# A change to a kernel

A Trainium2 kernel in raw Bass. Each change is traced through the code before it is run; then its result is given, and at the end why.

## The inputs

From the reference program:

~~~python
kernel_name = 'mk_lm_tower_d1_tok_ids1024_r4_90a37d'
~~~

The reference program's inputs, by name, type and shape:

~~~text
x: int32 [4, 2048]
L0_tok_weight: float32 [8000, 256]
L0_attn_Wd_q_w: float32 [256, 128]
L0_attn_Wd_q_b: float32 [128]
L0_attn_Wu_q_w: float32 [128, 256]
L0_attn_Wu_q_b: float32 [256]
L0_attn_Wq_r_w: float32 [128, 256]
L0_attn_Wq_r_b: float32 [256]
L0_attn_Wk_r_w: float32 [256, 256]
L0_attn_Wk_r_b: float32 [256]
L0_attn_Wd_kv_w: float32 [256, 128]
L0_attn_Wd_kv_b: float32 [128]
L0_attn_Wu_k_w: float32 [128, 256]
L0_attn_Wu_k_b: float32 [256]
L0_attn_Wu_v_w: float32 [128, 256]
L0_attn_Wu_v_b: float32 [256]
L0_attn_Wo_w: float32 [256, 256]
L0_attn_Wo_b: float32 [256]
L0_ffn_w_router: float32 [256, 32]
L0_ffn_w_gate: float32 [32, 256, 256]
L0_ffn_w_up: float32 [32, 256, 256]
L0_ffn_w_down: float32 [32, 256, 256]
~~~

## The kernel

This version passes the check below. Parts that the changes do not touch are left out, as marked.

~~~python
from contextlib import ExitStack
import numpy as np
import concourse.bass as bass
from concourse import mybir
F32 = mybir.dt.float32
F32R = mybir.dt.float32r
BF16 = mybir.dt.bfloat16
I32 = mybir.dt.int32
ACT = mybir.ActivationFunctionType
ALU = mybir.AluOpType
AX = mybir.AxisListType
P = 128
BATCH, SEQ, DM = 4, 2048, 256
# ... lines 14 to 22 left out
CH = 512
CT = CH // P
CPB = SEQ // CH
NCH = T // CH
KD = DM // P
PARTS = 3
HALVES = 2
SROWS = 3 * HD
MROWS = SROWS + PARTS
BASE = P // 2
QUAD = 4
QUADS = BATCH * HEADS // QUAD
VW = 2 * HD
ROW = 2 * DM + 4
GATE_COL = 2 * DM
# ... lines 38 to 43 left out
    def sem(name):
        taken.append(nc.alloc_semaphore(name))
        return taken[-1]
    ctx.callback(clear)
    return sem
def phase_a(nc, dram, out):
    with ExitStack() as ctx:
        def sb(name, shape, dt=F32):
            return ctx.enter_context(nc.sbuf_tensor(name, shape, dt))
        sem = semaphores(nc, ctx)
# ... lines 54 to 59 left out
        w_uk = sb("w_uk", [LATENT, DM])
        w_kr = sb("w_kr", [P, KD, DM])
        w_uv = sb("w_uv", [LATENT, DM])
        b_cols = sb("b_cols", [P, 10])
        b_v = sb("b_v", [P, DM])
        ids = sb("ids", [P, 4, CT], I32)
        emb = sb("emb", [P, 4, CT, DM])
        stats = sb("stats", [P, 4, CT, 6])
        mv = sb("mv", [P, 4, CT, 2])
        var_eps = sb("var_eps", [P, 4, CT])
# ... lines 70 to 75 stand in the diff
        terms = sb("terms", [P, 2, 4, CH])
# ... lines 77 to 80 left out
        ps_t = ctx.enter_context(nc.psum_tensor("ps_t", [P, KD, CH], F32))
        ps_l = ctx.enter_context(nc.psum_tensor("ps_l", [P, 2, CH], F32))
# ... lines 83 to 88 left out
        half_set = sem("half_set")
        ones_set = sem("ones_set")
# ... lines 91 to 97 stand in the diff
        lat_ps = sem("lat_ps")
# ... lines 99 to 113 left out
        def after(b, k, n=1):
            return b * (CPB * n) + (k + 1) * n
        def uses(b, k, n, ring=2):
            return b * (CPB // ring * n) + (k // ring) * n
        with nc.Block() as block:
            @block.sync
            def _(sp):
# ... lines 121 to 132 left out
                def chunk(b, k, last):
                    par = k % 2
                    if not last:
                        sp.wait_ge(rows_in[k], b * (16 * CT) + 16 * CT)
                        nxt = dram["ids"][bass.ds(b * CPB + (k + 4), 1)].rearrange("a p t -> (a p) t")
# ... lines 138 to 163 left out
            def _(pool):
                def gather(b, k):
                    for t in range(CT):
                        pool.indirect_dma_start(
                            emb[:, k, t, :], None, dram["table"],
                            bass.IndirectOffsetOnAxis(ap=ids[:, k, t:t + 1], axis=0)).then_inc(rows_in[k], 16)
# ... lines 170 to 180 stand in the diff
                root(0, 0)
# ... lines 182 to 184 left out
                root(0, 1)
                def chunk(b, k, last):
                    ahead = None if last and k + 3 >= CPB else (b, k + 3) if k + 3 < CPB else (b + 1, k + 3 - CPB)
                    if ahead:
                        pool.wait_ge(norm_ok, b * (CPB * CT) + k * CT)
# ... lines 190 to 193 left out
                    pool.tensor_tensor(sums[:, 0, 0, :], terms[:, 0, 0, :], terms[:, 0, 1, :], ALU.subtract).then_inc(sums_ok[0], 1)
                    pool.tensor_tensor(sums[:, 0, 1, :], terms[:, 0, 2, :], terms[:, 0, 3, :], ALU.add).then_inc(sums_ok[0], 1)
# ... lines 196 to 205 stand in the diff
                for k in range(CPB):
                    chunk(BATCH - 1, k, True)
            @block.tensor
            def _(pe):
                def transpose(b, k):
                    pe.wait_ge(norm_ok, after(b, k, CT))
                    pe.wait_ge(nt_ok, b * CPB + k)
                    for t in range(CT):
                        for d in range(KD):
                            last = pe.transpose(ps_t[:, d, t * P:(t + 1) * P], normed[:, t, d * P:(d + 1) * P], ident[:])
                    last.then_inc(trans_ok, 1)
# ... lines 217 to 223 left out
                def rotary(b, k, x):
# ... lines 225 to 229 left out
                    for eo in range(2):
                        cols = slice(eo * P, (eo + 1) * P)
# ... lines 232 to 254 left out
                def chunk(b, k, last):
                    more = not (last and k == CPB - 1)
                    nxt = (b, k + 1) if k + 1 < CPB else (b + 1, 0)
# ... lines 258 to 273 left out
            def _(act):
                def copy_nt(b, k):
                    act.wait_ge(trans_ok, after(b, k))
                    act.activation(normed_t[:, k % 2], ps_t[:], ACT.Copy).then_inc(nt_ok, 1)
                def copy_lat(b, k):
                    for x in range(2):
# ... lines 280 to 286 stand in the diff
                    act.wait_ge(full_ok[x], after(b, k, 2))
                    act.wait_ge(parts_out[k % 2], uses(b, k, STORES * 16))
                    act.activation(parts[:, k % 2, x, 0].bitcast(F32R), full[:, x], ACT.Copy).then_inc(high_ok[x], 1)
                def chunk(b, k, last):
                    more = not (last and k == CPB - 1)
                    nxt = (b, k + 1) if k + 1 < CPB else (b + 1, 0)
                    if more:
                        copy_nt(*nxt)
                    split(b, k, 0)
# ... lines 296 to 301 stand in the diff
                for k in range(CPB):
                    chunk(BATCH - 1, k, True)
            @block.vector
            def _(dve):
                def row_stats(b, k):
                    dve.wait_ge(rows_in[k], b * (16 * CT) + 16 * CT)
                    for t in range(CT):
                        dve.bn_stats(stats[:, k, t, :], emb[:, k, t, :]).then_inc(stats_raw, 1)
# ... lines 310 to 321 stand in the diff
                    if x == 0:
                        dve.wait_ge(sums_ok[0], b * (CPB * 2) + k * 2)
                    for n, (eo, tab) in enumerate(((0, cos_sb), (1, sin_sb), (1, cos_sb), (0, sin_sb))):
                        dve.scalar_tensor_tensor(terms[:, x, n, :], ps_r[:, eo, :], b_cols[:, 2 + 4 * x + eo:3 + 4 * x + eo],
                                                 tab[:, pos], ALU.add, ALU.mult).then_inc(terms_ok[x], 1)
# ... lines 327 to 332 left out
                                                 sums[:, x, eo, :], ALU.add, ALU.add).then_inc(full_ok[x], 1)
# ... lines 334 to 340 stand in the diff
                dve.wait_ge(const_in, 16 * NCONST)
                dve.wait_ge(tables_in, 32)
# ... lines 343 to 350 stand in the diff
                        dve.wait_ge(val_ps, after(b, k, 2) - (1 - h))
# ... lines 352 to 355 left out
                    if ahead:
                        row_stats(*ahead)
                        dve.wait_ge(stats_raw, after(*ahead, CT))
# ... lines 359 to 371 left out
def phase_b(nc, dram, out):
# ... lines 373 to 380 left out
    MAXIMA = GROUPS * 2
    MAX_UNIT = HP * QT * KC
    STEPS = QUADS // 2
    LEAD = MAX_UNIT + 10
    LAG = 2
    BANKS = 3
    RING = 16
    SLOTS_PV = RING // QUAD
    TURN = 13
    def places(last):
# ... lines 391 to 398 left out
        for place, (kind, i) in enumerate(order):
            bank = place % BANKS
# ... lines 401 to 411 left out
        def sb(name, shape, dt=F32):
            return ctx.enter_context(nc.sbuf_tensor(name, shape, dt))
        sem = semaphores(nc, ctx)
# ... lines 415 to 576 left out
                def normalise(step, lu):
                    pool.wait_ge(recip_in[lu % 2], step * (UNITS // 2 * 16) + (lu // 2) * 16 + 16)
                    pool.wait_ge(heads_out_done[lu % 2], step * (UNITS // 2 * 16) + (lu // 2) * 16)
                    pool.tensor_tensor(heads_out[:, lu % 2, :], weighted[:, lu % 2, :], recip_rows[:, lu % 2, :], ALU.mult).then_inc(heads_ok, 1)
# ... lines 581 to 760 left out
EXPERT_RING = 4
class ExpertWeights:
    def __init__(self, nc, ctx):
        shape = [P, EXPERT_RING, 2 * KD, FF]
        self.gate = ctx.enter_context(nc.sbuf_tensor("w_gate", shape, F32))
        self.up = ctx.enter_context(nc.sbuf_tensor("w_up", shape, F32))
        self.down = ctx.enter_context(nc.sbuf_tensor("w_down", [P, EXPERT_RING, 2 * FF // P, DM], F32))
        sem = semaphores(nc, ctx)
# ... lines 769 to 776 left out
def phase_c(nc, dram, out, experts):
    NCONST = 6
    FAR = float(1 << 20)
    with ExitStack() as ctx:
        def sb(name, shape, dt=F32):
            return ctx.enter_context(nc.sbuf_tensor(name, shape, dt))
        sem = semaphores(nc, ctx)
        ident = sb("ident_c", [P, P])
        tri_f = sb("tri_f", [P, P])
        earlier = sb("earlier", [P, P], BF16)
        all_ones = sb("all_ones", [P, P], BF16)
        w_o = sb("w_o", [P, KD, DM])
# ... lines 789 to 795 stand in the diff
        resid = sb("resid", [P, 2, CT, DM])
        stats = sb("stats_c", [P, CT, 6])
        mv = sb("mv_c", [P, 2, CT, 2])
        var_eps = sb("var_eps_c", [P, 2, CT])
# ... lines 800 to 805 stand in the diff
        is_top = sb("is_top", [P, 2, CT, EXPERTS])
# ... lines 807 to 815 left out
        place = sb("place", [P, 2, CT])
# ... lines 817 to 819 left out
        ps_p = ctx.enter_context(nc.psum_tensor("ps_p", [P, 2, CH], F32))
        ps_t = ctx.enter_context(nc.psum_tensor("ps_tc", [P, KD, CH], F32))
        ps_l = ctx.enter_context(nc.psum_tensor("ps_lc", [P, CT, EXPERTS], F32))
        ps_c = ctx.enter_context(nc.psum_tensor("ps_c", [P, 16, EXPERTS], F32))
        const_in = sem("const_in_c")
        cleared = sem("cleared")
# ... lines 826 to 832 stand in the diff
        proj_ps = sem("proj_ps")
        resid_ok = sem("resid_ok")
# ... lines 835 to 841 stand in the diff
        trans_ok = sem("trans_ok_c")
# ... lines 843 to 861 left out
        scattered = [sem(f"scattered{i}") for i in range(CPB)]
        rows_out = [sem(f"rows_out{i}") for i in range(CPB)]
        def after(b, k, n=1):
# ... lines 865 to 872 stand in the diff
            with eng.Fori(0, BATCH - 1) as b:
                for k in range(CPB):
                    chunk(b, k, False)
            for k in range(CPB):
                chunk(BATCH - 1, k, True)
        with nc.Block() as block:
            @block.sync
            def _(sp):
# ... lines 881 to 887 stand in the diff
                def load_tokens(b, k):
                    sp.dma_start(token_no[:, k], dram["tokens"][bass.ds(b * CPB + k, 1)].rearrange("a p t -> (a p) t")).then_inc(token_in[k], 16)
                for dst, src in ((ident, dram["ident"]), (tri_f, dram["tri"]), (b_o, dram["b_o"].to_broadcast([P, DM])),
                                 (w_o, dram["w_o"].rearrange("(k p) n -> p k n", p=P)),
# ... lines 892 to 913 stand in the diff
                    if not (last and k + 3 >= CPB):
                        if not (isinstance(b, int) and b == 0 and k == 0):
                            sp.wait_ge(token_ok, before(b, k))
                        load_tokens(*nxt(b, k, 3))
                    if last and k < EXPERT_RING:
                        experts.load(sp, dram, 0, k)
                loops(sp, chunk)
                for k in range(CPB):
                    sp.wait_ge(rows_out[k], BATCH * 16)
                    sp.wait_ge(scattered[k], BATCH * CT * 16)
            @block.gpsimd
# ... lines 925 to 955 stand in the diff
                        pool.indirect_dma_start(
                            dram["slot_rows"], bass.IndirectOffsetOnAxis(ap=slot[:, k, t:t + 1], axis=0),
                            rows[:, k, t, :], None, bounds_check=SLOTS - 1, oob_is_err=False).then_inc(scattered[k], 16)
                loops(pool, chunk)
# ... lines 960 to 971 stand in the diff
                def transpose(b, k):
                    pe.wait_ge(norm_ok, after(b, k, CT))
                    pe.wait_ge(trans_ok, before(b, k))
                    for t in range(CT):
                        for d in range(KD):
                            mm = pe.transpose(ps_t[:, d, t * P:(t + 1) * P], rows[:, k, t, d * P:(d + 1) * P], ident[:])
                    mm.then_inc(trans_ps, 1)
                def logits(b, k):
                    pe.wait_ge(trans_ok, after(b, k))
                    pe.wait_ge(below_ok, before(b, k))
                    for t in range(CT):
                        for d in range(KD):
                            mm = pe.matmul(ps_l[:, t, :], rows_t[:, k % 2, d, t * P:(t + 1) * P], w_router[:, d, :],
                                           start=d == 0, stop=d == KD - 1)
                    mm.then_inc(logits_ps, 1)
                def count(b, k):
                    pe.wait_ge(onehot_ok, after(b, k))
                    pe.wait_ge(carry_ok, before(b, k))
                    for t in range(CT + 1):
                        for u in range(t):
                            mm = pe.matmul(ps_c[:, t, :], all_ones[:], onehot[:, k % 2, u, :], start=u == 0, stop=t == CT and u == CT - 1)
                        if t < CT:
                            pe.matmul(ps_c[:, t, :], earlier[:], onehot[:, k % 2, t, :], start=t == 0, stop=True)
                    mm.then_inc(count_ps, 1)
                pe.wait_ge(const_in, 16 * NCONST)
# ... lines 997 to 1022 stand in the diff
                def wide(ap):
                    return ap.rearrange("p (t a) -> p t a", a=1).to_broadcast([P, CT, EXPERTS])
                def residual(b, k):
                    dve.wait_ge(bias_ok, after(b, k))
                    for h in range(2):
                        dve.wait_ge(proj_ps, after(b, k, 2) - (1 - h))
                        dve.tensor_tensor(resid[:, k % 2, 2 * h:2 * h + 2, :], ps_p[:, h, :].rearrange("p (t n) -> p t n", t=2),
                                          emb_bias[:, k % 2, 2 * h:2 * h + 2, :], ALU.add).then_inc(resid_ok, 1)
                def row_stats(b, k):
                    dve.wait_ge(resid_ok, after(b, k, 2))
                    for t in range(CT):
                        dve.bn_stats(stats[:, t, :], resid[:, k % 2, t, :]).then_inc(stats_raw, 1)
# ... lines 1035 to 1047 stand in the diff
                def top_logit(b, k):
                    dve.wait_ge(logits_ps, after(b, k))
                    dve.tensor_reduce(top[:, k % 2], ps_l[:], AX.X, ALU.max).then_inc(top_ok, 1)
                def compare(b, k):
                    dve.wait_ge(top_ok, after(b, k))
                    dve.tensor_tensor(is_top[:, k % 2], ps_l[:], wide(top[:, k % 2]), ALU.is_equal).then_inc(is_top_ok, 1)
                    dve.tensor_tensor(below_top[:, k % 2], ps_l[:], wide(top[:, k % 2]), ALU.subtract).then_inc(below_ok, 1)
                def mark(b, k):
                    dve.wait_ge(is_top_ok, after(b, k))
                    dve.scalar_tensor_tensor(marked[:, k % 2], is_top[:, k % 2], -4.0 * EXPERTS, expert_no[:], ALU.mult, ALU.add).then_inc(marked_ok, 1)
                def choose(b, k):
                    dve.wait_ge(marked_ok, after(b, k))
                    dve.tensor_reduce(choice[:, k % 2], marked[:, k % 2], AX.X, ALU.min).then_inc(choice_ok, 1)
                def one_hot(b, k):
                    dve.wait_ge(choice_ok, after(b, k))
                    dve.tensor_tensor(onehot[:, k % 2], marked[:, k % 2], wide(choice[:, k % 2]), ALU.is_equal).then_inc(onehot_ok, 1)
                def gate(b, k):
                    dve.wait_ge(exp_ok, after(b, k))
                    dve.tensor_reduce(exp_sum[:, k % 2], expd[:, k % 2], AX.X, ALU.add).then_inc(sum_ok, 1)
                    dve.wait_ge(token_in[k], b * 16 + 16)
                    dve.wait_ge(scattered[k], b * (16 * CT))
                    dve.tensor_copy(rows[:, k, :, TOKEN_COL], token_no[:, k]).then_inc(token_ok, 1)
                    dve.wait_ge(sum_ok, after(b, k))
                    dve.reciprocal(rows[:, k, :, GATE_COL:GATE_COL + 1], exp_sum[:, k % 2].rearrange("p (t a) -> p t a", a=1)).then_inc(gate_ok, 1)
# ... lines 1072 to 1079 left out
                def slots(b, k):
                    dve.wait_ge(own_ok, after(b, k))
                    dve.tensor_reduce(place[:, k % 2], own_place[:, k % 2], AX.X, ALU.add).then_inc(place_ok, 1)
                    dve.wait_ge(place_ok, after(b, k))
                    dve.scalar_tensor_tensor(slot_near[:, k % 2], choice[:, k % 2], float(CAP), place[:, k % 2], ALU.mult, ALU.add).then_inc(near_ok, 1)
                    dve.tensor_scalar(over[:, k % 2], place[:, k % 2], float(CAP), FAR, ALU.is_ge, ALU.mult).then_inc(over_ok, 1)
                    dve.wait_ge(over_ok, after(b, k))
                    dve.wait_ge(scattered[k], b * (16 * CT))
                    dve.scalar_tensor_tensor(slot[:, k], slot_near[:, k % 2], 5.0 * EXPERTS * CAP, over[:, k % 2], ALU.add, ALU.add).then_inc(slot_ok, 1)
                dve.memset(all_ones[:], 1.0).then_inc(masks_ok, 1)
# ... lines 1090 to 1127 stand in the diff
    RING = EXPERT_RING
    STEPS = PAIRS_E // RING
    PS = 2 * CAP
    NB = PS // P
    HALF = P // 2
    assert PS % P == 0
    with ExitStack() as ctx:
        def sb(name, shape, dt=F32):
            return ctx.enter_context(nc.sbuf_tensor(name, shape, dt))
        sem = semaphores(nc, ctx)
        ident = sb("ident_d", [P, P])
        w_gate, w_up, w_down = experts.gate, experts.up, experts.down
        tokens = sb("tokens_d", [P, RING, NB], I32)
        rows = sb("rows_d", [P, RING, NB, ROW])
        rows_t = sb("rows_td", [P, 2, KD, PS])
        silu = sb("silu", [P, 2, 2, CAP])
        hidden = sb("hidden", [P, 2, 2, 2, CAP])
        result = sb("result", [P, 2, NB, DM])
        ps_t = [ctx.enter_context(nc.psum_tensor(f"ps_td{i}", [P, KD, 2 * P], F32)) for i in range(2)]
# ... lines 1147 to 1155 stand in the diff
        trans_ps = sem("trans_ps_d")
        trans_ok = sem("trans_ok_d")
# ... lines 1158 to 1161 left out
        down_ps = sem("down_ps")
        result_ok = [sem("result_ok0"), sem("result_ok1")]
        scattered = [sem("scattered_d0"), sem("scattered_d1")]
        NT = -(-NB // 2)
        def after(s, k, n=1):
            return s * (RING * n) + (k + 1) * n
        def before(s, k, n=1):
# ... lines 1169 to 1180 stand in the diff
                def load_rows(s, k):
                    src = dram["slot_rows"][bass.ds(s * (RING * PS) + k * PS, PS)].rearrange("(p b) r -> p b r", b=NB)
                    sp.dma_start(rows[:, k], src).then_inc(rows_in[k], 16)
                sp.dma_start(ident[:], dram["ident"]).then_inc(const_in, 16)
                for k in range(RING):
                    load_rows(0, k)
                def pair(s, k, last):
                    if last:
                        return
                    sp.wait_ge(down_ps, after(s, k, NB))
                    experts.load(sp, dram, s + 1, k)
# ... lines 1192 to 1198 stand in the diff
            def _(pool):
                def pair(s, k, last):
                    for i in range(NB):
                        n = NB * k + i
# ... lines 1203 to 1219 stand in the diff
                    pe.wait_ge(rows_in[k], s * 16 + 16)
                    for i in range(NB):
                        b = NT * k + i // 2
                        if i % 2 == 0 and not (isinstance(s, int) and s == 0 and b < 2):
                            pe.wait_ge(trans_ok, s * (RING * NT) + b - 1)
                        for d in range(KD):
                            mm = pe.transpose(ps_t[b % 2][:, d, i % 2 * P:(i % 2 + 1) * P], rows[:, k, i, d * P:(d + 1) * P], ident[:])
                        if i % 2 or i == NB - 1:
                            mm.then_inc(trans_ps, 1)
                def gate_up(s, k, e):
                    for bank, w, done, free in ((ps_g, w_gate, gate_ps, silu_ok), (ps_u, w_up, up_ps, hidden_ok)):
                        for m in range(2):
                            pe.wait_ge(free, s * (4 * RING) + 4 * k + 2 * e)
                            for d in range(KD):
                                by_half = rows_t[:, k % 2, d, :].rearrange("p (b e c) -> p b e c", e=2, c=HALF)
                                mm = pe.matmul(bank[m][:, 0:CAP], w[:, k, KD * e + d, m * P:(m + 1) * P],
# ... lines 1236 to 1243 stand in the diff
                            mm = pe.matmul(ps_y[n % 2][e * HALF:(e + 1) * HALF, 0:DM], hidden[:, k % 2, e, f, i * HALF:(i + 1) * HALF],
                                           w_down[:, k, (FF // P) * e + f, :], start=f == 0, stop=f == FF // P - 1)
                    mm.then_inc(down_ps, 1)
                pe.wait_ge(const_in, 16)
                transpose(0, 0)
                def pair(s, k, last):
# ... lines 1250 to 1262 stand in the diff
                    for i in range(NT):
                        b = NT * k + i
                        cols = min(2 * P, PS - 2 * P * i)
                        act.wait_ge(trans_ps, s * (RING * NT) + b + 1)
                        act.activation(rows_t[:, k % 2, :, 2 * P * i:2 * P * i + cols], ps_t[b % 2][:, :, 0:cols], ACT.Copy).then_inc(trans_ok, 1)
                def silus(s, k, e):
                    for m in range(2):
                        act.wait_ge(gate_ps, s * (4 * RING) + 4 * k + 2 * e + m + 1)
                        act.wait_ge(hidden_ok, s * (4 * RING) + 4 * k + 2 * e)
# ... lines 1272 to 1282 stand in the diff
                    dve.wait_ge(rows_in[k], s * 16 + 16)
                    dve.wait_ge(scattered[k % 2], s * (RING // 2 * NB * 16) + (k // 2) * NB * 16)
                    dve.tensor_copy(tokens[:, k, :], rows[:, k, :, TOKEN_COL]).then_inc(tokens_ok, 1)
                def multiply(s, k, e):
                    for m in range(2):
                        dve.wait_ge(silu_ok, s * (4 * RING) + 4 * k + 2 * e + m + 1)
                        dve.wait_ge(up_ps, s * (4 * RING) + 4 * k + 2 * e + m + 1)
                        dve.tensor_tensor(hidden[:, k % 2, e, m, :], ps_u[m][:, 0:CAP], silu[:, e, m, :], ALU.mult).then_inc(hidden_ok, 1)
                def add(s, k, i):
                    n = NB * k + i
                    dve.wait_ge(down_ps, s * (RING * NB) + n + 1)
                    dve.scalar_tensor_tensor(result[:, k % 2, i, :], ps_y[n % 2][:, 0:DM], rows[:, k, i, GATE_COL:GATE_COL + 1],
                                             rows[:, k, i, DM:2 * DM], ALU.mult, ALU.add).then_inc(result_ok[n % 2], 1)
                def pair(s, k, last):
                    multiply(s, k, 0)
                    multiply(s, k, 1)
# ... lines 1299 to 1305 stand in the diff
    if "A" in phases:
# ... lines 1307 to 1315 left out
def tables():
    pos = np.arange(SEQ, dtype=np.float32)[:, None]
    pair = np.arange(DM // 2, dtype=np.float32)
# ... lines 1319 to 1321 left out
def laid_out(inputs):
# ... lines 1323 to 1326 left out
    cols = [a("Wd_q_b"), a("Wd_kv_b")]
# ... lines 1328 to 1341 left out
def program(nc, arrays, phases="ABCD"):
    dram = {}
    for name, array in arrays.items():
        dt = I32 if array.dtype == np.int32 else F32
        dram[name] = nc.dram_tensor(f"in_{name}", array.shape, dt, kind="ExternalInput").ap()
    dram["qk"] = [nc.dram_tensor(f"split_{x}", (BATCH * HEADS, PARTS, 2, HD // 2, SEQ), BF16, kind="Internal").ap() for x in "qk"]
    dram["vext"] = nc.dram_tensor("vext", (QUADS, SEQ, QUAD * VW), F32, kind="Internal").ap()
    dram["emb"] = nc.dram_tensor("emb_rows", (T, DM), F32, kind="Internal").ap()
    dram["att"] = nc.dram_tensor("att", (BATCH * HEADS, VW, SEQ), F32, kind="Internal").ap()
    dram["recip"] = nc.dram_tensor("recip_rows_dram", (2, QUAD, CH), F32, kind="Internal").ap()
    dram["rows"] = nc.dram_tensor("rows", (T, ROW), F32, kind="Internal").ap()
# ... lines 1353 to 1364 left out
~~~

## The check

Each version is built for the chip and then run in the instruction-level simulator with its race detector on. The run must end, and the outputs must be finite and agree with the reference within bounds. A version can fail by a data race, a semaphore race, a deadlock, NaN or inf, wrong values, a read of memory that it has not written, or a refusal by the build. The simulator fills memory that was never written with NaN and refuses most reads of bytes that still belong to an earlier tile.

## Change 1, to the kernel above

~~~diff
--- before.py
+++ after.py
@@ -70,6 +70,9 @@
         rstd = sb("rstd", [P, 4, CT])
         neg_half = sb("neg_half", [P, CT])
         eps_sb = sb("eps_sb", [P, CT])
+        no_mean = sb("no_mean", [P, CT])
+        neg_mean = sb("neg_mean", [P, 4, CT])
+        shift = sb("shift", [P, 4, CT])
         normed = sb("normed", [P, CT, DM])
         normed_t = sb("normed_t", [P, 2, KD, CH])
         lat = sb("lat", [P, 2, 2, CH])
@@ -91,7 +94,9 @@
         stats_raw = sem("stats_raw")
         stats_ok = sem("stats_ok")
         eps_ok = sem("eps_ok")
+        neg_mean_ok = sem("neg_mean_ok")
         rstd_ok = sem("rstd_ok")
+        shift_ok = sem("shift_ok")
         norm_ok = sem("norm_ok")
         trans_ok = sem("trans_ok")
         nt_ok = sem("nt_ok")
@@ -170,11 +175,16 @@
                 def root(b, k):
                     pool.wait_ge(stats_ok, after(b, k, CT))
                     pool.tensor_tensor(var_eps[:, k, :], mv[:, k, :, 1], eps_sb[:], ALU.add).then_inc(eps_ok, 1)
+                    pool.tensor_tensor(neg_mean[:, k, :], no_mean[:], mv[:, k, :, 0], ALU.subtract).then_inc(neg_mean_ok, 1)
                     pool.wait_ge(eps_ok, after(b, k))
                     pool.tensor_tensor(rstd[:, k, :], var_eps[:, k, :], neg_half[:], ALU.pow).then_inc(rstd_ok, 1)
+                    pool.wait_ge(rstd_ok, after(b, k))
+                    pool.wait_ge(neg_mean_ok, after(b, k))
+                    pool.tensor_tensor(shift[:, k, :], neg_mean[:, k, :], rstd[:, k, :], ALU.mult).then_inc(shift_ok, 1)
                 pool.memset(neg_half[:], -0.5).then_inc(half_set, 1)
                 pool.memset(eps_sb[:], EPS).then_inc(half_set, 1)
-                pool.wait_ge(half_set, 2)
+                pool.memset(no_mean[:], 0.0).then_inc(half_set, 1)
+                pool.wait_ge(half_set, 3)
                 for k in range(2):
                     pool.wait_ge(ids_in[k], 16)
                     gather(0, k)
@@ -196,10 +206,10 @@
                     if ahead:
                         gather(*ahead)
                     for x in range(2):
+                        if x == 1 and not (last and k + 2 >= CPB):
+                            root(*((b, k + 2) if k + 2 < CPB else (b + 1, k + 2 - CPB)))
                         pool.wait_ge(high_ok[x], after(b, k))
                         pool.tensor_tensor(parts[:, k % 2, x, 1].bitcast(F32R), full[:, x], parts[:, k % 2, x, 0], ALU.subtract).then_inc(low_ok[x], 1)
-                    if not (last and k + 2 >= CPB):
-                        root(*((b, k + 2) if k + 2 < CPB else (b + 1, k + 2 - CPB)))
                 with pool.Fori(0, BATCH - 1) as b:
                     for k in range(CPB):
                         chunk(b, k, False)
@@ -280,7 +290,15 @@
                         act.wait_ge(lat_ps, after(b, k, 2) - (1 - x))
                         act.activation(lat[:, k % 2, x, :], ps_l[:, x, :], ACT.Identity,
                                        bias=b_cols[:, x:x + 1]).then_inc(lat_ok, 1)
+                def normalise(b, k):
+                    act.wait_ge(shift_ok, after(b, k))
+                    act.wait_ge(trans_ok, b * CPB + k)
+                    for t in range(CT):
+                        act.activation(normed[:, t, :], emb[:, k, t, :], ACT.Identity, bias=shift[:, k, t:t + 1],
+                                       scale=rstd[:, k, t:t + 1]).then_inc(norm_ok, 1)
+                normalise(0, 0)
                 copy_nt(0, 0)
+                normalise(0, 1)
                 act.wait_ge(const_in, 16 * NCONST)
                 copy_lat(0, 0)
                 def split(b, k, x):
@@ -296,6 +314,8 @@
                     if more:
                         copy_lat(*nxt)
                     split(b, k, 1)
+                    if not (last and k + 2 >= CPB):
+                        normalise(*((b, k + 2) if k + 2 < CPB else (b + 1, k + 2 - CPB)))
                 with act.Fori(0, BATCH - 1) as b:
                     for k in range(CPB):
                         chunk(b, k, False)
@@ -310,12 +330,6 @@
                 def row_moments(b, k):
                     for t in range(CT):
                         dve.bn_aggr(mv[:, k, t, :], stats[:, k, t, :]).then_inc(stats_ok, 1)
-                def normalise(b, k):
-                    dve.wait_ge(rstd_ok, after(b, k))
-                    dve.wait_ge(trans_ok, b * CPB + k)
-                    for t in range(CT):
-                        dve.tensor_scalar(normed[:, t, :], emb[:, k, t, :], mv[:, k, t, 0:1], rstd[:, k, t:t + 1],
-                                          ALU.subtract, ALU.mult).then_inc(norm_ok, 1)
                 def rope_terms(b, k, x):
                     pos = slice(k * CH, (k + 1) * CH)
                     dve.wait_ge(rot_ps[x], after(b, k))
@@ -334,7 +348,6 @@
                 row_stats(0, 0)
                 dve.wait_ge(stats_raw, CT)
                 row_moments(0, 0)
-                normalise(0, 0)
                 row_stats(0, 1)
                 dve.wait_ge(stats_raw, 2 * CT)
                 row_moments(0, 1)
@@ -343,8 +356,6 @@
                 dve.wait_ge(ones_set, 1)
                 def chunk(b, k, last):
                     rope_terms(b, k, 0)
-                    if not (last and k == CPB - 1):
-                        normalise(*((b, k + 1) if k + 1 < CPB else (b + 1, 0)))
                     add_content(b, k, 0)
                     dve.wait_ge(val_out[k % 2], uses(b, k, CT * 16))
                     for h in range(2):
@@ -789,7 +800,7 @@
         w_router = sb("w_router", [P, KD, EXPERTS])
         b_o = sb("b_o", [P, DM])
         expert_no = sb("expert_no", [P, CT, EXPERTS])
-        att_t = sb("att_t", [P, 2, KD, CH])
+        att_t = sb("att_t", [P, CPB, KD, CH])
         emb = sb("emb_c", [P, CPB, CT, DM])
         token_no = sb("token_no", [P, CPB, CT], I32)
         emb_bias = sb("emb_bias", [P, 2, CT, DM])
@@ -800,6 +811,9 @@
         rstd = sb("rstd_c", [P, 2, CT])
         neg_half = sb("neg_half_c", [P, CT])
         eps_sb = sb("eps_c", [P, CT])
+        no_mean = sb("no_mean_c", [P, CT])
+        neg_mean = sb("neg_mean_c", [P, 2, CT])
+        shift = sb("shift_c", [P, 2, CT])
         rows = sb("rows_c", [P, CPB, CT, ROW])
         rows_t = sb("rows_t", [P, 2, KD, CH])
         top = sb("top", [P, 2, CT])
@@ -826,7 +840,7 @@
         token_ok = sem("token_ok")
         half_set = sem("half_set_c")
         masks_ok = sem("masks_ok")
-        att_in = [sem("att_in0"), sem("att_in1")]
+        att_in = [sem(f"att_in{i}") for i in range(CPB)]
         emb_in = [sem(f"emb_in{i}") for i in range(CPB)]
         token_in = [sem(f"token_in{i}") for i in range(CPB)]
         bias_ok = sem("bias_ok")
@@ -835,7 +849,9 @@
         stats_raw = sem("stats_raw_c")
         stats_ok = sem("stats_ok_c")
         eps_ok = sem("eps_ok_c")
+        neg_mean_ok = sem("neg_mean_ok_c")
         rstd_ok = sem("rstd_ok_c")
+        shift_ok = sem("shift_ok_c")
         norm_ok = sem("norm_ok_c")
         base_ok = sem("base_ok")
         trans_ps = sem("trans_ps_c")
@@ -865,8 +881,6 @@
             return b * (CPB * n) + (k + 1) * n
         def before(b, k, n=1):
             return b * (CPB * n) + k * n
-        def slot_after(b, k, n):
-            return b * (CPB // 2 * n) + (k // 2 + 1) * n
         def nxt(b, k, by=1):
             return (b, k + by) if k + by < CPB else (b + 1, k + by - CPB)
         def loops(eng, chunk):
@@ -881,7 +895,7 @@
                 def load_heads(b, k):
                     for d in range(KD):
                         att = dram["att"][bass.ds(b * HEADS + d * (HEADS // KD), HEADS // KD), 0:HD, k * CH:(k + 1) * CH]
-                        sp.dma_start(att_t[:, k % 2, d], att).then_inc(att_in[k % 2], 16)
+                        sp.dma_start(att_t[:, k, d], att).then_inc(att_in[k], 16)
                 def load_emb(b, k):
                     row = b * SEQ + k * CH
                     sp.dma_start(emb[:, k], dram["emb"][bass.ds(row, CH)].rearrange("(t p) n -> p t n", p=P)).then_inc(emb_in[k], 16)
@@ -892,22 +906,17 @@
                                  (w_router, dram["w_router"].rearrange("(k p) n -> p k n", p=P)),
                                  (expert_no, dram["expert_no"].rearrange("p (t e) -> p t e", e=EXPERTS))):
                     sp.dma_start(dst[:], src).then_inc(const_in, 16)
-                def load_next_heads(b, k):
-                    sp.wait_ge(proj_ps, after(b, k, 2))
-                    load_heads(*nxt(b, k, 2))
-                for k in range(2):
+                for k in range(CPB):
                     load_heads(0, k)
-                for k in range(CPB):
                     load_emb(0, k)
                 for k in range(3):
                     load_tokens(0, k)
-                load_next_heads(0, 0)
                 def chunk(b, k, last):
                     if not last:
                         sp.wait_ge(bias_ok, after(b, k))
                         load_emb(b + 1, k)
-                    if not (last and k + 3 >= CPB):
-                        load_next_heads(b, k + 1)
+                        sp.wait_ge(proj_ps, after(b, k, 2))
+                        load_heads(b + 1, k)
                     row = b * SEQ + k * CH
                     sp.wait_ge(base_ok, after(b, k))
                     sp.dma_start(out[bass.ds(row, CH)].rearrange("(t p) n -> p t n", p=P), rows[:, k, :, DM:2 * DM]).then_inc(rows_out[k], 16)
@@ -925,31 +934,37 @@
             def _(pool):
                 def add_bias(b, k):
                     pool.wait_ge(emb_in[k], b * 16 + 16)
-                    pool.wait_ge(resid_ok, before(b, k, 2))
+                    if not (isinstance(b, int) and b == 0 and k < 2):
+                        pool.wait_ge(resid_ok, before(b, k, 2) - 2)
                     pool.tensor_tensor(emb_bias[:, k % 2], emb[:, k], b_o[:].rearrange("p (a n) -> p a n", a=1).to_broadcast([P, CT, DM]),
                                        ALU.add).then_inc(bias_ok, 1)
                 def root(b, k):
                     pool.wait_ge(stats_ok, after(b, k, CT))
                     pool.tensor_tensor(var_eps[:, k % 2, :], mv[:, k % 2, :, 1], eps_sb[:], ALU.add).then_inc(eps_ok, 1)
+                    pool.tensor_tensor(neg_mean[:, k % 2, :], no_mean[:], mv[:, k % 2, :, 0], ALU.subtract).then_inc(neg_mean_ok, 1)
                     pool.wait_ge(eps_ok, after(b, k))
                     pool.tensor_tensor(rstd[:, k % 2, :], var_eps[:, k % 2, :], neg_half[:], ALU.pow).then_inc(rstd_ok, 1)
+                    pool.wait_ge(rstd_ok, after(b, k))
+                    pool.wait_ge(neg_mean_ok, after(b, k))
+                    pool.tensor_tensor(shift[:, k % 2, :], neg_mean[:, k % 2, :], rstd[:, k % 2, :], ALU.mult).then_inc(shift_ok, 1)
                 pool.memset(neg_half[:], -0.5).then_inc(half_set, 1)
                 pool.memset(eps_sb[:], EPS).then_inc(half_set, 1)
+                pool.memset(no_mean[:], 0.0).then_inc(half_set, 1)
                 pool.memset(rows[:, :, :, 2 * DM:ROW], 0.0).then_inc(cleared, 1)
-                pool.wait_ge(half_set, 2)
+                pool.wait_ge(half_set, 3)
                 pool.wait_ge(const_in, 16 * NCONST)
                 add_bias(0, 0)
+                add_bias(0, 1)
                 root(0, 0)
-                add_bias(0, 1)
                 root(0, 1)
                 add_bias(0, 2)
                 def chunk(b, k, last):
+                    if not (last and k + 2 >= CPB):
+                        root(*nxt(b, k, 2))
                     pool.wait_ge(base_ok, after(b, k))
                     pool.wait_ge(gate_ok, after(b, k))
                     pool.wait_ge(token_ok, after(b, k))
                     pool.wait_ge(slot_ok, after(b, k))
-                    if not (last and k + 2 >= CPB):
-                        root(*nxt(b, k, 2))
                     if not (last and k + 3 >= CPB):
                         add_bias(*nxt(b, k, 3))
                     for t in range(CT):
@@ -960,12 +975,12 @@
             @block.tensor
             def _(pe):
                 def project(b, k):
-                    pe.wait_ge(att_in[k % 2], slot_after(b, k, 32))
+                    pe.wait_ge(att_in[k], b * 32 + 32)
                     for t in range(CT):
                         if t % 2 == 0:
                             pe.wait_ge(resid_ok, before(b, k, 2))
                         for d in range(KD):
-                            mm = pe.matmul(ps_p[:, t // 2, t % 2 * DM:(t % 2 + 1) * DM], att_t[:, k % 2, d, t * P:(t + 1) * P],
+                            mm = pe.matmul(ps_p[:, t // 2, t % 2 * DM:(t % 2 + 1) * DM], att_t[:, k, d, t * P:(t + 1) * P],
                                            w_o[:, d, :], start=d == 0, stop=d == KD - 1)
                         if t % 2:
                             mm.then_inc(proj_ps, 1)
@@ -997,26 +1012,41 @@
                 project(0, 0)
                 project(0, 1)
                 transpose(0, 0)
+                logits(0, 0)
+                project(0, 2)
                 pe.wait_ge(masks_ok, 2)
                 def chunk(b, k, last):
-                    logits(b, k)
-                    if not (last and k + 2 >= CPB):
-                        project(*nxt(b, k, 2))
+                    more = not (last and k == CPB - 1)
+                    if more:
+                        transpose(*nxt(b, k))
                     count(b, k)
-                    if not (last and k == CPB - 1):
-                        transpose(*nxt(b, k))
+                    if more:
+                        logits(*nxt(b, k))
+                    if not (last and k + 3 >= CPB):
+                        project(*nxt(b, k, 3))
                 loops(pe, chunk)
             @block.scalar
             def _(act):
                 def copy_t(b, k):
                     act.wait_ge(trans_ps, after(b, k))
                     act.activation(rows_t[:, k % 2], ps_t[:], ACT.Copy).then_inc(trans_ok, 1)
+                def normalise(b, k):
+                    act.wait_ge(shift_ok, after(b, k))
+                    act.wait_ge(rows_out[k], b * 16)
+                    act.wait_ge(scattered[k], b * (16 * CT))
+                    for t in range(CT):
+                        act.activation(rows[:, k, t, 0:DM], resid[:, k % 2, t, :], ACT.Identity, bias=shift[:, k % 2, t:t + 1],
+                                       scale=rstd[:, k % 2, t:t + 1]).then_inc(norm_ok, 1)
                 def chunk(b, k, last):
+                    if not (last and k == CPB - 1):
+                        copy_t(*nxt(b, k))
                     act.wait_ge(below_ok, after(b, k))
                     act.activation(expd[:, k % 2], below_top[:, k % 2], ACT.Exp).then_inc(exp_ok, 1)
-                    if not (last and k == CPB - 1):
-                        copy_t(*nxt(b, k))
+                    if not (last and k + 2 >= CPB):
+                        normalise(*nxt(b, k, 2))
+                normalise(0, 0)
                 copy_t(0, 0)
+                normalise(0, 1)
                 loops(act, chunk)
             @block.vector
             def _(dve):
@@ -1035,13 +1065,6 @@
                 def row_moments(b, k):
                     for t in range(CT):
                         dve.bn_aggr(mv[:, k % 2, t, :], stats[:, t, :]).then_inc(stats_ok, 1)
-                def normalise(b, k):
-                    dve.wait_ge(rstd_ok, after(b, k))
-                    dve.wait_ge(rows_out[k], b * 16)
-                    dve.wait_ge(scattered[k], b * (16 * CT))
-                    for t in range(CT):
-                        dve.tensor_scalar(rows[:, k, t, 0:DM], resid[:, k % 2, t, :], mv[:, k % 2, t, 0:1], rstd[:, k % 2, t:t + 1],
-                                          ALU.subtract, ALU.mult).then_inc(norm_ok, 1)
                 def base(b, k):
                     dve.wait_ge(norm_ok, after(b, k, CT))
                     dve.tensor_tensor(rows[:, k, :, DM:2 * DM], resid[:, k % 2], rows[:, k, :, 0:DM], ALU.add).then_inc(base_ok, 1)
@@ -1090,38 +1113,34 @@
                 dve.memset(carry[:], 0.0).then_inc(carry_set, 1)
                 dve.wait_ge(const_in, 16 * NCONST)
                 dve.tensor_copy(earlier[:], tri_f[:]).then_inc(masks_ok, 1)
-                residual(0, 0)
-                row_stats(0, 0)
-                dve.wait_ge(stats_raw, CT)
-                row_moments(0, 0)
-                normalise(0, 0)
+                for k in range(2):
+                    residual(0, k)
+                    row_stats(0, k)
+                    dve.wait_ge(stats_raw, (k + 1) * CT)
+                    row_moments(0, k)
                 base(0, 0)
                 dve.wait_ge(carry_set, 1)
                 dve.wait_ge(cleared, 1)
                 def chunk(b, k, last):
-                    more = not (last and k == CPB - 1)
-                    n = nxt(b, k)
+                    more = not (last and k + 2 >= CPB)
+                    n = nxt(b, k, 2)
+                    top_logit(b, k)
+                    compare(b, k)
+                    mark(b, k)
+                    choose(b, k)
+                    one_hot(b, k)
                     if more:
                         residual(*n)
-                    top_logit(b, k)
-                    if more:
                         row_stats(*n)
-                    compare(b, k)
-                    if more:
                         dve.wait_ge(stats_raw, after(*n, CT))
-                    mark(b, k)
+                    gate(b, k)
                     if more:
                         row_moments(*n)
-                    choose(b, k)
-                    one_hot(b, k)
-                    gate(b, k)
-                    if more:
-                        normalise(*n)
                     counts(b, k)
-                    if more:
-                        base(*n)
                     own(b, k)
                     slots(b, k)
+                    if not (last and k == CPB - 1):
+                        base(*nxt(b, k))
                 loops(dve, chunk)
 def phase_d(nc, dram, out, experts):
     PAIRS_E = EXPERTS // 2
@@ -1147,9 +1166,7 @@
         ps_g = [ctx.enter_context(nc.psum_tensor(f"ps_g{i}", [P, CH], F32)) for i in range(2)]
         ps_u = [ctx.enter_context(nc.psum_tensor(f"ps_u{i}", [P, CH], F32)) for i in range(2)]
         ps_y = [ctx.enter_context(nc.psum_tensor(f"ps_y{i}", [P, CH], F32)) for i in range(2)]
-        carrier = sb("carrier", [P, 1])
         const_in = sem("const_in_d")
-        carried = sem("carried")
         gate_up_in, down_in = experts.gate_up_in, experts.down_in
         tokens_ok = sem("tokens_ok")
         rows_in = [sem(f"rows_in_d{i}") for i in range(RING)]
@@ -1169,12 +1186,10 @@
             return s * (RING * n) + k * n
         def nxt(s, k, by=1):
             return (s, k + by) if k + by < RING else (s + 1, k + by - RING)
-        def loops(eng, pair):
-            with eng.Fori(0, STEPS - 1) as s:
+        def loops(pair):
+            for s in range(STEPS):
                 for k in range(RING):
-                    pair(s, k, False)
-            for k in range(RING):
-                pair(STEPS - 1, k, True)
+                    pair(s, k, s == STEPS - 1)
         with nc.Block() as block:
             @block.sync
             def _(sp):
@@ -1192,7 +1207,7 @@
                     for n in range(NB * k + NB - 2, NB * k + NB):
                         sp.wait_ge(result_ok[n % 2], s * (RING * NB // 2) + n // 2 + 1)
                     load_rows(s + 1, k)
-                loops(sp, pair)
+                loops(pair)
                 for i in range(2):
                     sp.wait_ge(scattered[i], PAIRS_E // 2 * NB * 16)
             @block.gpsimd
@@ -1203,17 +1218,10 @@
                         if i == 0:
                             pool.wait_ge(tokens_ok, after(s, k))
                         pool.wait_ge(result_ok[n % 2], s * (RING * NB // 2) + n // 2 + 1)
-                        if not last:
-                            carry_wait(s, k, i)
                         pool.indirect_dma_start(out, bass.IndirectOffsetOnAxis(ap=tokens[:, k, i:i + 1], axis=0),
                                                 result[:, k % 2, i, :], None,
                                                 bounds_check=T - 1, oob_is_err=False).then_inc(scattered[k % 2], 16)
-                def carry_wait(s, k, n):
-                    pool.wait_ge(carried, s * (RING * NB) + k * NB + n + 1)
-                    pool.tensor_tensor(carrier[:], carrier[:], carrier[:], ALU.mult).then_inc(carried, 1)
-                pool.memset(carrier[:], 0.0).then_inc(carried, 1)
-                pool.wait_ge(carried, 1)
-                loops(pool, pair)
+                loops(pair)
             @block.tensor
             def _(pe):
                 def transpose(s, k):
@@ -1236,8 +1244,9 @@
                                                by_half[:, :, e, :], start=d == 0, stop=d == KD - 1)
                             mm.then_inc(done, 1)
                 def down(s, k, i):
-                    n = NB * k + i
-                    pe.wait_ge(result_ok[n % 2], s * (RING * NB // 2) + n // 2)
+                    n = s * (RING * NB) + NB * k + i
+                    if n >= 2:
+                        pe.wait_ge(result_ok[n % 2], n // 2)
                     pe.wait_ge(hidden_ok, s * (4 * RING) + 4 * k + 4)
                     for f in range(FF // P):
                         for e in range(2):
@@ -1250,13 +1259,13 @@
                     pe.wait_ge(gate_up_in[k], s * 64 + 64)
                     pe.wait_ge(trans_ok, after(s, k, NT))
                     gate_up(s, k, 0)
+                    gate_up(s, k, 1)
                     if not (last and k == RING - 1):
                         transpose(*nxt(s, k))
-                    gate_up(s, k, 1)
                     pe.wait_ge(down_in[k], s * 32 + 32)
                     for i in range(NB):
                         down(s, k, i)
-                loops(pe, pair)
+                loops(pair)
             @block.scalar
             def _(act):
                 def copy_t(s, k):
@@ -1272,11 +1281,11 @@
                         act.activation(silu[:, e, m, :], ps_g[m][:, 0:CAP], ACT.Silu).then_inc(silu_ok, 1)
                 def pair(s, k, last):
                     silus(s, k, 0)
+                    silus(s, k, 1)
                     if not (last and k == RING - 1):
                         copy_t(*nxt(s, k))
-                    silus(s, k, 1)
                 copy_t(0, 0)
-                loops(act, pair)
+                loops(pair)
             @block.vector
             def _(dve):
                 def read_tokens(s, k):
@@ -1299,7 +1308,7 @@
                     read_tokens(s, k)
                     for i in range(NB):
                         add(s, k, i)
-                loops(dve, pair)
+                loops(pair)
 def build(nc, dram, out, phases="ABCD"):
     dram["slot_rows"] = nc.dram_tensor("slot_rows", (SLOTS, ROW), F32, kind="Internal").ap()
     dram["halves"] = [nc.dram_tensor(f"halves_{x}", (BATCH * HEADS, HALVES, 2, HD // 2, SEQ), F32, kind="Internal").ap() for x in "qk"]
~~~

### Trace

1. The hunks in order.
 - A: new buffers `no_mean`, `neg_mean`, `shift`; new semaphores `neg_mean_ok`, `shift_ok`.
 - A, Pool: `root` gains a subtract and a multiply; `half_set` goes to 3; `root(k+2)` moves ahead of the x = 1 low part.
 - A: `normalise` moves from Vector to Scalar, as Identity with `scale=rstd`, `bias=shift`.
 - C: `att_t` and `att_in` go from 2 slots to CPB = 4; the same three small buffers and two semaphores are added; `slot_after` is removed.
 - C, Sync: heads for batch b+1 load in chunk (b,k). Pool: the `add_bias` wait is one chunk weaker and `root` comes earlier.
 - C: PE order changes; `normalise` moves to Scalar; Vector runs residual and statistics two chunks ahead.
 - D: `carrier` and `carried` go; the loop is unrolled; `down` uses a global n; transpose and copy come after both halves.

2. Operands. `activation` with [P,1] fp32 scale and bias is legal: the Trainium skill's ScalarE page gives func(scale*in+bias) with per-partition pointers. x*rstd + (0-mean)*rstd equals the old (x-mean)*rstd up to fp32 rounding. Pool's added operations touch SBUF only. `no_mean` is memset before `half_set` reaches 3, and `pool.wait_ge(half_set, 3)` precedes the first root. Each Pool read of a Pool result (`rstd_ok`, `neg_mean_ok`) has its wait.

3. Phase A start. Scalar: `normalise(0,0)` needs `shift_ok` 1 and trans_ok 0; `copy_nt(0,0)` needs trans_ok 1, which PE gives after norm_ok 4; `normalise(0,1)` needs shift_ok 2 and trans_ok 1. Vector's statistics no longer wait on either. Nothing here circles.

4. Phase A, middle trip. Scalar chunk k ends with `normalise(k+2)`, waiting for `trans_ok >= b*CPB + k` evaluated at k+2, so chunk k+1 has been transposed out of the single `normed`. Its transpose needs norm_ok for k+1, issued in Scalar chunk k-1. `copy_nt(nxt)` at the start of chunk k therefore finds its source.

5. Phase A reuse. Can `rstd` or `shift` slot (k+2)%4 be rewritten while Scalar reads it? Pool chunk k waits `norm_ok >= b*16 + 4k`, so chunks through k-1 are normalised, and the slot's old owner is k-2. The gather into slot k-1 has the same wait. `mv` is rewritten only after rows_in of the new gather, itself behind norm_ok. The Scalar read of `emb` follows rows_in through Vector statistics, Pool root and `shift_ok`.

6. Could root before low part 1 lock? It needs stats_ok for k+2, hence rows gathered in Pool chunk k-1 and Vector reaching `row_moments`. Vector runs `row_stats(*ahead)` then waits stats_raw, needing val_ps but nothing from this chunk's x = 1 low part. The call to `row_moments` lies in left-out lines; the printed order puts the stats_raw wait right before them. No cycle is visible.

7. Phase C start. Pool adds bias 0 and 1 into the two slots without a wait, roots 0 and 1, then `add_bias(0,2)` waits resid_ok >= 4-2 = 2, chunk 0 complete. In general 2n-2 covers chunks 0..n-2, and slot n%2 belonged to n-2. PE: project 0, project 1 (resid_ok 2), transpose 0 (norm_ok 4), logits 0, project 2 (resid_ok 4). Vector's prologue does residual 0 and 1 before `base(0,0)`, so these all arrive.

8. Phase C, chunk (0,0). PE transposes 1 (Scalar's prologue normalise 1 gives norm_ok 8); count 0 needs onehot 1; logits 1 needs trans_ok 2 and below_ok 1; project 3 needs resid_ok 6. Vector: top, compare, one_hot, `residual(0,2)` with bias_ok 3 and proj_ps 6, gate 0 with exp_ok 1, moments 2. Scalar: copy 1, exp 0, then normalise 2 with shift_ok 3. Pool starts with root 2 at stats_ok 12, which Vector issues after gate 0, and gate 0 waits only on Scalar's exp, issued before normalise 2. No circle.

9. Chunk (0,1): PE transpose 2 needs norm_ok 12 from Scalar's previous chunk; Vector residual 3 needs project 3, already queued. Crossing the batch: normalise(1,0) in Scalar chunk (0,2) waits rows_out[0] >= 16 and scattered[0] >= 64, from Sync and Pool chunk (0,0). Last batch: guards k+2 (Pool root, Scalar, Vector) and k+3 (PE, add_bias) stop at chunk 15 in all queues.

10. Phase C reuse. Does residual k+2 overwrite `resid[:, k%2]` under Scalar's normalise k? `base(k)` at the end of Vector chunk k-1 waited norm_ok after k, so that read is over. Moments k+2 overwrite `mv` after the same wait, which follows shift_ok. Root k+2 rewrites rstd and shift after stats_ok of k+2, hence also after norm_ok of k. Vector's base write to `rows` is now behind rows_out and scattered through norm_ok. `rows_t` slot n%2: trans_ps for n comes after logits n-2 on PE, whose matmuls complete in order by the skill's TensorE page.

11. Heads: slot k is reloaded after `proj_ps >= after(b,k,2)`, and PE waits b*32+32 for two DMAs of 16 per batch. The reload cannot feed the earlier wait. `att_t` grows 8 KiB to 16; with rows at 33, emb 16, experts 48 and the others, the printed buffers come to about 145 KiB, far below 208.

12. Phase D. Global n = s*(4*NB) + NB*k + i keeps parity with Vector's local n since 4*NB is even; n//2 equals the old threshold, and n < 2 needs no wait. Unrolled s is an int, and the `s == 0 and b < 2` exemption hits only the first two blocks. `carried` had no waiter but Pool itself; result_ok and tokens_ok still guard each scatter.

13. Phase D order. PE does gate_up 0, gate_up 1 (silu_ok 4k+2, hidden_ok 4k+2), then transpose next; Scalar does silus 0, silus 1, copy next. silus 1 needs gate_ps already issued and Vector's multiply 0, so Scalar reaches the copies and PE's transposes get trans_ok b-1. `rows_t` slot (k+1)%2 was last read by pair k-1, earlier on PE. The order is consistent.

14. Forecast: no fault follows from the printed lines. The riskiest new access is residual k+2 writing `resid[:, k%2]` beside Scalar's normalise k; `dve.wait_ge(norm_ok, after(b, k, CT))` in `base` closes it. The remaining doubt is the unseen place of phase A's `row_moments`.

Verdict before the run: it passes the check (chance of passing: 85 in 100).

### Result

The version passed the check. It also gave the right result on a Trainium2 chip.

## Why change 1 passed

A near version failed with a data race:

~~~text
PsumBankConflict: PSUM bank conflict (core 0): DVE READ(ps_y0) and the earlier PE WRITE(ps_y0) both use PSUM bank 6, partitions 0-31, and nothing orders them: the earlier instruction is PE instruction #17519 and engine DVE is only synchronized with PE instructions through #17512.
Prior Instruction I-29041 :  PE Matmult out=[dt.float32@ps_y0_set+256:[[512, 64], [1, 256]]] in=[dt.float32@w_down_set+256:[[4096, 128], [1, 256]], dt.float32@hidden_set+448:[[2560, 128], [1, 64]]] start_tensor_calc=False stop_tensor_calc=True tile_size=(128, 64) tile_position=(0, 0) 
[cut]
~~~

From that version to this one:

~~~diff
--- before.py
+++ after.py
@@ -1191,6 +1191,4 @@
                 for k in range(RING):
                     pair(s, k, s == STEPS - 1)
-        def place(n):
-            return n % 2, slice(n // 2 % 2 * DM, (n // 2 % 2 + 1) * DM)
         with nc.Block() as block:
             @block.sync
@@ -1248,11 +1246,10 @@
                 def down(s, k, i):
                     n = s * (RING * NB) + NB * k + i
-                    bank, cols = place(n)
-                    if n >= 4:
-                        pe.wait_ge(result_ok[bank], n // 2 - 1)
+                    if n >= 2:
+                        pe.wait_ge(result_ok[n % 2], n // 2)
                     pe.wait_ge(hidden_ok, s * (4 * RING) + 4 * k + 4)
                     for f in range(FF // P):
                         for e in range(2):
-                            mm = pe.matmul(ps_y[bank][e * HALF:(e + 1) * HALF, cols], hidden[:, k % 2, e, f, i * HALF:(i + 1) * HALF],
+                            mm = pe.matmul(ps_y[n % 2][e * HALF:(e + 1) * HALF, 0:DM], hidden[:, k % 2, e, f, i * HALF:(i + 1) * HALF],
                                            w_down[:, k, (FF // P) * e + f, :], start=f == 0, stop=f == FF // P - 1)
                     mm.then_inc(down_ps, 1)
@@ -1304,6 +1301,5 @@
                     n = NB * k + i
                     dve.wait_ge(down_ps, s * (RING * NB) + n + 1)
-                    bank, cols = place(n)
-                    dve.scalar_tensor_tensor(result[:, k % 2, i, :], ps_y[bank][:, cols], rows[:, k, i, GATE_COL:GATE_COL + 1],
+                    dve.scalar_tensor_tensor(result[:, k % 2, i, :], ps_y[n % 2][:, 0:DM], rows[:, k, i, GATE_COL:GATE_COL + 1],
                                              rows[:, k, i, DM:2 * DM], ALU.mult, ALU.add).then_inc(result_ok[n % 2], 1)
                 def pair(s, k, last):
~~~

It could most easily have broken at the `ps_y` banks of phase D, where change 1 rewrote the wait in `down`. There are two banks, picked by `n % 2`, so PE's matmuls for n reuse the bank that `add` reads for n-2. `pe.wait_ge(result_ok[n % 2], n // 2)` needs n // 2 finished adds of that parity, the latest being n-2. In the other direction Vector waits for `down_ps`. So the two engines never hold one bank together.

The near version split each bank into two column halves through `place(n)` and waited only for `n // 2 - 1`, which is n-4. PE could then write one half while Vector still read n-2 in the other. Its message fits: a PE write at `ps_y0_set+256`, against `DVE READ(ps_y0)`, in bank 6, partitions 0-31. The read's columns are cut from the message; likely they are the first half, for n-2.

The rule, from the skill's PSUM page and matched by the message, is that two engines must be ordered per bank and 32-partition quadrant, disjoint columns included. The near version on a chip: not run.

The trace in hindsight. The forecast was right. Step 12 decided the place the near version broke, but only by "equals the old threshold"; it did not derive that n // 2 means add n-2 is finished. Step 5 is false in "Pool chunk k waits": the wait stands under `if ahead:`, so chunk 1 of the last batch runs `root` without it; chunk 0's wait for 48 covers slot 3. Step 8 is false in "gate 0 waits only on Scalar's exp": `gate` also waits on `token_in`, `scattered` and `sum_ok`; for gate 0 `scattered` asks 0 and the prologue loads the tokens. Step 7 is false in "without a wait": `add_bias` skips only the `resid_ok` wait for those two chunks and still waits on `emb_in[k]`. Step 11's 33 for `rows` is thousands of bytes; 4 * 4 * 516 * 4 bytes is 32.25 KiB. Step 6 rested on left-out lines, and step 11's total on partly unseen buffers; the pass settles both for the simulator, and the correct chip run shows no harm there.

To carry over. When a change alters a wait that guards PSUM reuse between TensorE and VectorE, work out which earlier read the count proves finished and check that it is the last one in that whole bank and quadrant, not merely in those columns.
